# Half-0 feed-forward input path: staging of the transposed normalised blocks, the Winograd sums and their high/low split

A Trainium2 kernel in raw Bass, reviewed for correctness before it was run.

## The reference

~~~python
import numpy as np
import jax
import jax.numpy as jnp
def _softmax(x, axis=-1):
    return jax.nn.softmax(x, axis=axis)
def _gelu(x):
    return jax.nn.gelu(x, approximate=True)
def _silu(x):
    return jax.nn.silu(x)
def _sigmoid(x):
    return jax.nn.sigmoid(x)
def _layernorm(x, axis=-1, eps=1e-05):
    m = jnp.mean(x, axis=axis, keepdims=True)
    v = jnp.var(x, axis=axis, keepdims=True)
    return (x - m) / jnp.sqrt(v + eps)
def _scatter_add(tgt, idx, src, axis=0):
    return tgt.at[idx].add(src)
def _segment_sum(src, seg, n):
    return jax.ops.segment_sum(src, seg, n)
kernel_name = 'mk_flamingo_gated_d1_seqx_r4_cf50c5'
def setup_inputs(seed: int=0):
    np.random.seed(seed)
    _w = jnp.asarray
    def _rec_inputs():
        import jax
        import jax.numpy as jnp
        _rk = jax.random.key(seed)
        x = 7.22e-05 + 1 * jax.random.normal(jax.random.fold_in(_rk, 1), (8, 256, 512), jnp.float32)
        _lenS = 256 - jax.random.randint(jax.random.fold_in(_rk, 7), (8,), 0, max(1, 256 // 4) + 1, jnp.int32)
        _lenS2 = 256 - jax.random.randint(jax.random.fold_in(_rk, 8), (8,), 0, max(1, 256 // 4) + 1, jnp.int32)
        _ctx_2048P = jax.random.normal(jax.random.fold_in(_rk, 11), (8, 16, 512), jnp.float32)
        _ctx_2048c = jax.random.dirichlet(jax.random.fold_in(_rk, 511), 0.3 * jnp.ones((16,), jnp.float32), (8, 256))
        _ctx_2048t = jnp.einsum('bsk,bkd->bsd', _ctx_2048c, _ctx_2048P)
        _ctx_2048t = _ctx_2048t * jax.lax.rsqrt(jnp.mean(jnp.square(_ctx_2048t)) + 1e-12) * 0.953939
        ctx_2048 = 4.13588e-05 + 0.999923 * (_ctx_2048t + 0.3 * jax.random.normal(jax.random.fold_in(_rk, 611), (8, 256, 512), jnp.float32))
        _g = jax.random.normal(jax.random.fold_in(_rk, 9001), (2, 1), jnp.float32)
        _g = jnp.sign(_g) * jnp.maximum(jnp.abs(_g), 1.0) + (_g == 0) * 1.0
        g_xattn = _g[0]
        g_ffn = _g[1]
        return (x, ctx_2048, g_xattn, g_ffn)
    x, ctx_2048, g_xattn, g_ffn = _rec_inputs()
    def _L0_xattn_setup():
        import jax, jax.numpy as jnp
        import numpy as np
        import math
        EMBED = 512
        HEADS = 32
        GROUPS = 8
        GROUP_HEADS = HEADS // GROUPS
        HEAD_DIM = EMBED // HEADS
        B, S = (4, 256)
        key = jax.random.key(seed)
        ks = jax.random.split(key, 8)
        sc = 0.02
        return {'q': jax.random.normal(ks[0], (B, S, EMBED), jnp.float32), 'k': jax.random.normal(ks[1], (B, S, EMBED), jnp.float32), 'v': jax.random.normal(ks[2], (B, S, EMBED), jnp.float32), 'Wq': jax.random.normal(ks[3], (EMBED, EMBED), jnp.float32) * sc, 'Wk': jax.random.normal(ks[4], (GROUPS * HEAD_DIM, EMBED), jnp.float32) * sc, 'Wv': jax.random.normal(ks[5], (GROUPS * HEAD_DIM, EMBED), jnp.float32) * sc, 'Wfc': jax.random.normal(ks[6], (EMBED, EMBED), jnp.float32) * sc, 'bfc': jnp.zeros((EMBED,), jnp.float32)}
    _L0_xattn_all = _L0_xattn_setup()
    _L0_xattn_in = {k: v for k, v in _L0_xattn_all.items() if k in ('Wq', 'Wk', 'Wv', 'Wfc', 'bfc')}
    del _L0_xattn_all
    def _L0_ffn_setup():
        import jax, jax.numpy as jnp
        import numpy as np
        HIDDEN = 512
        INTER = 2048
        MOE_INTER = 256
        N_ROUTED = 8
        NUM_LOCAL = 8
        TOP_K = 2
        B, S = (4, 512)
        def _mlp(x, gw, uw, dw):
            g = x @ gw.T
            u = x @ uw.T
            return g * jax.nn.sigmoid(g) * u @ dw.T
        key = jax.random.key(seed)
        ks = jax.random.split(key, 8)
        std = 0.02
        return {'hidden_states': jax.random.normal(ks[0], (B, S, HIDDEN), jnp.float32), 'router_weight': jax.random.normal(ks[1], (N_ROUTED, HIDDEN), jnp.float32) * std, 'sh_gate': jax.random.normal(ks[2], (INTER, HIDDEN), jnp.float32) * std, 'sh_up': jax.random.normal(ks[3], (INTER, HIDDEN), jnp.float32) * std, 'sh_down': jax.random.normal(ks[4], (HIDDEN, INTER), jnp.float32) * std, 'r_gate': jax.random.normal(ks[5], (MOE_INTER, HIDDEN), jnp.float32) * std, 'r_up': jax.random.normal(ks[6], (MOE_INTER, HIDDEN), jnp.float32) * std, 'r_down': jax.random.normal(ks[7], (HIDDEN, MOE_INTER), jnp.float32) * std}
    _L0_ffn_all = _L0_ffn_setup()
    _L0_ffn_in = {k: v for k, v in _L0_ffn_all.items() if k in ('router_weight', 'sh_gate', 'sh_up', 'sh_down', 'r_gate', 'r_up', 'r_down')}
    del _L0_ffn_all
    return {'x': x, 'ctx_2048': ctx_2048, 'g_xattn': g_xattn, 'g_ffn': g_ffn, 'L0_xattn_Wq': _L0_xattn_in['Wq'], 'L0_xattn_Wk': _L0_xattn_in['Wk'], 'L0_xattn_Wv': _L0_xattn_in['Wv'], 'L0_xattn_Wfc': _L0_xattn_in['Wfc'], 'L0_xattn_bfc': _L0_xattn_in['bfc'], 'L0_ffn_router_weight': _L0_ffn_in['router_weight'], 'L0_ffn_sh_gate': _L0_ffn_in['sh_gate'], 'L0_ffn_sh_up': _L0_ffn_in['sh_up'], 'L0_ffn_sh_down': _L0_ffn_in['sh_down'], 'L0_ffn_r_gate': _L0_ffn_in['r_gate'], 'L0_ffn_r_up': _L0_ffn_in['r_up'], 'L0_ffn_r_down': _L0_ffn_in['r_down']}
def reference(x, ctx_2048, g_xattn, g_ffn, L0_xattn_Wq, L0_xattn_Wk, L0_xattn_Wv, L0_xattn_Wfc, L0_xattn_bfc, L0_ffn_router_weight, L0_ffn_sh_gate, L0_ffn_sh_up, L0_ffn_sh_down, L0_ffn_r_gate, L0_ffn_r_up, L0_ffn_r_down):
    import jax
    import jax.numpy as jnp
    def _L0_xattn_ref(q, k, v, Wq, Wk, Wv, Wfc, bfc):
        import jax, jax.numpy as jnp
        import numpy as np
        import math
        EMBED = 512
        HEADS = 32
        GROUPS = 8
        GROUP_HEADS = HEADS // GROUPS
        HEAD_DIM = EMBED // HEADS
        B, S = (4, 256)
        N, S_, _ = q.shape
        qh = (q @ Wq.T).reshape(N, S_, HEADS, HEAD_DIM).transpose(0, 2, 1, 3)
        kh = (k @ Wk.T).reshape(N, S_, GROUPS, HEAD_DIM).transpose(0, 2, 1, 3)
        vh = (v @ Wv.T).reshape(N, S_, GROUPS, HEAD_DIM).transpose(0, 2, 1, 3)
        kh = jnp.repeat(kh, GROUP_HEADS, axis=1)
        vh = jnp.repeat(vh, GROUP_HEADS, axis=1)
        score = jnp.einsum('bhqd,bhkd->bhqk', qh, kh) / math.sqrt(HEAD_DIM)
        attn = jax.nn.softmax(score, axis=-1)
        out = jnp.einsum('bhqk,bhkd->bhqd', attn, vh)
        out = out.transpose(0, 2, 1, 3).reshape(N, S_, EMBED)
        return out @ Wfc.T + bfc
    def _L0_ffn_ref(hidden_states, router_weight, sh_gate, sh_up, sh_down, r_gate, r_up, r_down):
        import jax, jax.numpy as jnp
        import numpy as np
        HIDDEN = 512
        INTER = 2048
        MOE_INTER = 256
        N_ROUTED = 8
        NUM_LOCAL = 8
        TOP_K = 2
        B, S = (4, 512)
        def _mlp(x, gw, uw, dw):
            g = x @ gw.T
            u = x @ uw.T
            return g * jax.nn.sigmoid(g) * u @ dw.T
        Bsz, Seq, H = hidden_states.shape
        x = hidden_states.reshape(-1, H)
        logits = x.astype(jnp.float32) @ router_weight.astype(jnp.float32).T
        topk_vals, topk_idx = jax.lax.top_k(logits, TOP_K)
        topk_w = jax.nn.softmax(topk_vals, axis=-1)
        slot_mask = (topk_idx < NUM_LOCAL).astype(topk_w.dtype)
        comb_w = jnp.sum(topk_w * slot_mask, axis=-1).astype(x.dtype)
        shared = _mlp(x, sh_gate, sh_up, sh_down)
        routed = _mlp(x, r_gate, r_up, r_down) * comb_w[:, None]
        return (shared + routed).reshape(Bsz, Seq, H)
    x = x + jnp.tanh(g_xattn[0]) * _L0_xattn_ref(_layernorm(x, axis=-1), ctx_2048, ctx_2048, L0_xattn_Wq, L0_xattn_Wk, L0_xattn_Wv, L0_xattn_Wfc, L0_xattn_bfc)
    x = x + jnp.tanh(g_ffn[0]) * _L0_ffn_ref(_layernorm(x, axis=-1), L0_ffn_router_weight, L0_ffn_sh_gate, L0_ffn_sh_up, L0_ffn_sh_down, L0_ffn_r_gate, L0_ffn_r_up, L0_ffn_r_down)
    return x
_drawn_inputs = setup_inputs
def setup_inputs(seed=0):
    import zlib
    import numpy as np
    out = dict(_drawn_inputs(seed))
    spreads = {'L0_xattn_bfc': (0.0, 0.1)}
    factors = {'L0_xattn_Wq': 8.0, 'L0_xattn_Wk': 8.0, 'L0_ffn_router_weight': 8.0}
    for name, (base, spread) in spreads.items():
        noise = np.random.default_rng([zlib.crc32(name.encode()), seed]).standard_normal(out[name].shape)
        drawn = base * np.exp(spread * noise) if base else spread * noise
        out[name] = jnp.asarray(drawn.astype(out[name].dtype))
    for name, factor in factors.items():
        out[name] = (out[name] * factor).astype(out[name].dtype)
    return out
~~~

## The kernel before

This version passed the check below.

Parts that the change does not touch are left out, as marked.

~~~python
import numpy as np
import concourse.bass as bass
from concourse import mybir
from contextlib import ExitStack
B, S, D = 8, 256, 512
HEADS, GROUPS, DH = 32, 8, 16
SHARED, ROUTED, EXPERTS = 2048, 256, 8
P = 128
T = B * S
DC = D // P
BLOCK = 2 * S
BLOCKS = T // BLOCK
TILES = BLOCK // P
HC = P // DH
CHUNKS = HEADS // HC
STEPS = 2 * CHUNKS
RH = HEADS // GROUPS
KV = GROUPS * DH
UNITS = 8
CONSTS = 2
SM = P // 2 + 1
MROW = SM
ST = MROW + 1
VW = 32
FBLOCKS = (SHARED + ROUTED) // P
PAIRS = FBLOCKS // 2
HALVES = 2
HTILES = T // P // HALVES
HTOK = T // HALVES
EPS = 1e-5
S1, S2, S3, S4, A11, A12, A22, A21 = range(8)
B22, B11, B21, T1, T2, T3, T4 = range(7)
TERMS = {1: (A11, B11), 2: (A12, B21), 3: (S4, B22), 4: (A22, T4), 5: (S1, T1), 6: (S2, T2), 7: (S3, T3)}
SLOT = 2 * P
def build(nc, x, ctxT, wq, wk, wv, wfc, bfc, g_x, g_f, w_gu, w_dn, w_r, out):
    f32, f32r = mybir.dt.float32, mybir.dt.float32r
    ALU, ACT, AX = mybir.AluOpType, mybir.ActivationFunctionType, mybir.AxisListType
    q_scr = nc.dram_tensor("q_scr", (2, BLOCKS, CHUNKS, P, BLOCK), f32, kind="Internal").ap()
    k_scr = nc.dram_tensor("k_scr", (2, BLOCKS, P, BLOCK), f32, kind="Internal").ap()
    with ExitStack() as ctx:
        def sem(name):
            return ctx.enter_context(nc.semaphore(name))
        def sb(name, shape, dt=f32, where=ctx):
            return where.enter_context(nc.sbuf_tensor(name, shape, dt))
# ... lines 45 to 99 left out
        wq_raw, wkv_raw = pflat[:, 0:DC * D], pflat[:, DC * D:DC * D + 2 * DC * KV]
        x7_h = sb("x7_h", [P, 7, 2, BLOCK], f32r)
        x7_l = sb("x7_l", [P, 7, 2, BLOCK], f32r)
        w_h0 = sb("w_h0", [P, 7, SLOT], f32r)
        w_l0 = sb("w_l0", [P, 7, SLOT], f32r)
        r1 = sb("r1", [P, BLOCK])
        raw1 = sb("raw1", [P, 8, SLOT])
        w_h1 = sb("w_h1", [P, 7, SLOT], f32r)
        w_l1 = sb("w_l1", [P, 7, SLOT], f32r)
        u2 = sb("u2", [P, BLOCK])
        u3 = sb("u3", [P, BLOCK])
# ... lines 111 to 117 left out
        dn_l = sb("dn_l", [P, 2, D], f32r)
        xs1 = sb("xs1", [P, TILES - 1, 8, SLOT])
        logT = sb("logT", [P, BLOCK])
        strips = sb("strips", [P, TILES, EXPERTS])
# ... lines 122 to 125 left out
        bank = [ctx.enter_context(nc.psum_tensor(f"bank{i}", [P, 512], f32)) for i in range(8)]
        STB, OTB, TPB, PJ = bank[2:4], bank[4], bank[5], bank[6:8]
        Y = bank[4:8]
# ... lines 129 to 148 left out
        v_cp, vt_tr, vt_cp = sem("v_cp"), sem("vt_tr"), sem("vt_cp")
        f_mm, f_add, ln2_stats, ln2_var = sem("f_mm"), sem("f_add"), sem("ln2_stats"), sem("ln2_var")
        sm_full, max_ok = sem("sm_full"), sem("max_ok")
        mt_tr, mt_cp = sem("mt_tr"), sem("mt_cp")
        st_full, exp_ok, pv_ok = sem("st_full"), sem("exp_ok"), sem("pv_ok")
        ob_ok, rden_ok, norm_ok, at_ok, a_hi, a_lo = (sem("ob_ok"), sem("rden_ok"), sem("norm_ok"), sem("at_ok"),
                                                      sem("a_hi"), sem("a_lo"))
        rs2_ok, nm2_ok = sem("rs2_ok"), sem("nm2_ok")
        xn2_ok, x2_tr, x2_cp, t_ok, x7_hi, x7_ok = (sem("xn2_ok"), sem("x2_tr"), sem("x2_cp"), sem("t_ok"), sem("x7_hi"),
                                                    sem("x7_ok"))
        sums, gu_hi, gu_ok, dn_hi, dn_ok = sem("sums"), sem("gu_hi"), sem("gu_ok"), sem("dn_hi"), sem("dn_ok")
        full = {k: sem(f"full{k}") for k in TERMS}
        r1_ok, u2_ok, u3_ok, s0_ok, s1_ok = sem("r1_ok"), sem("u2_ok"), sem("u3_ok"), sem("s0_ok"), sem("s1_ok")
        c22_ok, c21_ok, c12_ok = sem("c22_ok"), sem("c21_ok"), sem("c12_ok")
        hid_ok, h_hi, h_lo = [sem("hid0_ok"), sem("hid1_ok")], [sem("h_hi0"), sem("h_hi1")], [sem("h_lo0"), sem("h_lo1")]
        y_full, acc_ok = sem("y_full"), sem("acc_ok")
        wr_ok, lg_mm, lg_cp, lg_tr, lg_ok, top_ok, comb_ok, e_ok, order = (
            sem("wr_ok"), sem("lg_mm"), sem("lg_cp"), sem("lg_tr"), sem("lg_ok"), sem("top_ok"), sem("comb_ok"),
            sem("e_ok"), sem("order"))
        LOTS = (0, TILES, (BLOCKS - 1) * TILES, BLOCKS * TILES)
        def sm_banks(n):
            return 4 if isinstance(n, int) and n < 2 else 2
        def x_bank(tb, j):
            return bank[j] if isinstance(tb, int) and tb == 0 else PJ[j % 2]
        def split_unit(s):
            return 5 if s in (3, 6, 7) else 4
        def tile_at(half, k):
            return HTILES * half + k // 2 + 4 * (k % 2)
        def slot_of(half, j):
            return xs1[:, j - 1, :, :] if half and j else xs0[:, :, :]
        block = ctx.enter_context(nc.Block())
        def blocks(eng, body):
            body(0, True, False)
            with eng.Fori(1, BLOCKS - 1) as t:
                body(t, False, False)
            body(BLOCKS - 1, False, True)
        def pairs(eng, body):
            for half in range(HALVES):
                body(half, 0)
                with eng.Fori(1, PAIRS - 1) as m:
                    body(half, m)
                body(half, PAIRS - 1)
        X7_ORDER = (B11, T2, B21, T3, T1, T4, B22)
        LAST_BANK = (4, 5, 6, 7, 1, 0, 4, 5)
        LAST_ADDED = ((0, 1, 4, 5, 6, 7, 2, 3), tuple(range(HTILES)))
        def is_at(m, value):
            return isinstance(m, int) and m == value
        @block.sync
        def _(sp):
            def r(ap):
                return ap.bitcast(f32)
            def load_cx(tb, c):
                if not (isinstance(tb, int) and tb == 0 and c < 2):
                    sp.wait_ge(cx_split, DC * tb + c - 1)
                sp.dma_start(cx_raw[:, c % 2, :], ctxT[tb, c, :, :]).then_inc(in_cx[c % 2], 16)
            def write_q_high(tb, oc):
                sp.wait_ge(q_hi, CHUNKS * tb + oc + 1)
                sp.dma_start(q_scr[0, tb, oc, :, :], r(qx_h[:, oc % 2, :])).then_inc(q_wr[oc], 16)
            def write_q_low(tb, oc):
                sp.wait_ge(q_lo, CHUNKS * tb + oc + 1)
                sp.dma_start(q_scr[1, tb, oc, :, :], r(qx_l[:, oc % 2, :])).then_inc(q_wr[oc], 16)
            def read_q(tb, bb, c, n, fresh):
                if not fresh:
                    sp.wait_ge(st_full, UNITS * n)
                sp.wait_ge(q_wr[c], 32 * (tb + 1))
                for row, part in ((0, 0), (DH, 0), (2 * DH, 1)):
                    src = q_scr[part, tb, c, :, bb * S:(bb + 1) * S].rearrange("(h d) q -> d h q", d=DH)
                    sp.dma_start(r(q_st[row:row + DH, c, :, :]), src).then_inc(q_rd[c], 16)
            def write_k(tb):
# ... lines 218 to 221 left out
            def read_k(tb, bb):
                sp.wait_ge(k_wr, 32 * (tb + 1))
                for row, part in ((0, 0), (DH, 1), (2 * DH, 0)):
                    src = k_scr[part, tb, :, bb * S:(bb + 1) * S].rearrange("(g d) s -> d g s", d=DH)
                    sp.dma_start(r(k_st[row:row + DH, bb, :, :]), src).then_inc(k_rd[bb], 16)
            def put_max(n, slot):
# ... lines 228 to 315 left out
            def ahead(m, n):
                return (2 * m + n) % FBLOCKS if isinstance(m, int) else 2 * m + n
            def pair(half, m):
                M = PAIRS * half + m
# ... lines 320 to 341 left out
        def _(pool):
            g = nc.gpsimd
            def cx_low(tb, c):
                pool.wait_ge(cx_hi, DC * tb + c + 1)
                g.tensor_tensor(cx_l[:, c % 2, :], cx_raw[:, c % 2, :], cx_h[:, c % 2, :].bitcast(f32),
                                ALU.subtract).then_inc(cx_split, 1)
            def root(lot, a, b):
                g.tensor_scalar(rstd[:, lot, a:b], mv[:, lot, a:b, 1], EPS, 0.0, ALU.add, ALU.add).then_inc(var_ok, 1)
# ... lines 350 to 362 left out
                g.tensor_tensor(rstd[:, 0, a:b], rstd[:, 0, a:b], power[:, 0:b - a], ALU.pow).then_inc(rs_ok, 1)
            deviations(0)
            deviations(1)
            def add_bias(tb):
                pool.wait_ge(tb_ok, 1)
                for j in range(TILES):
                    pool.wait_ge(xn_ok, TILES * tb + j + 1)
                    tile = xa[:, bass.ds(TILES * tb + j, 1), :].rearrange("p a d -> p (a d)")
                    g.tensor_tensor(tile, tile, tbias[:, :], ALU.add).then_inc(xb_ok, 1)
            add_bias(0)
            def body(t, first, last):
                for s in range(STEPS):
                    n = STEPS * t + s
                    if last:
                        continue
                    if s in (1, 3):
                        cx_low(t + 1, s - 1)
                        cx_low(t + 1, s)
                    if first and s == 4:
                        deviations(2)
                    if s == 4:
                        add_bias(t + 1)
            blocks(pool, body)
            N = STEPS * BLOCKS
            def roots2(lot, a, b):
                pool.wait_ge(ln2_var, b)
                root(1, a, b)
                pool.wait_ge(var_ok, lot + len(LOTS))
                g.tensor_tensor(rstd[:, 1, a:b], rstd[:, 1, a:b], power[:, 0:b - a], ALU.pow).then_inc(rs2_ok, 1)
            def differences(k):
                at = xs0
                pool.wait_ge(x2_cp, 2 * k + 2)
                g.tensor_tensor(at[:, 1 + T1, :], at[:, 0, :], at[:, 1 + B11, :], ALU.subtract).then_inc(t_ok, 1)
                g.tensor_tensor(at[:, 1 + T3, :], at[:, 1 + B22, :], at[:, 0, :], ALU.subtract).then_inc(t_ok, 1)
                pool.wait_ge(t_ok, 4 * k + 1)
                g.tensor_tensor(at[:, 1 + T2, :], at[:, 1 + B22, :], at[:, 1 + T1, :], ALU.subtract).then_inc(t_ok, 1)
                pool.wait_ge(t_ok, 4 * k + 3)
                g.tensor_tensor(at[:, 1 + T4, :], at[:, 1 + B21, :], at[:, 1 + T2, :], ALU.subtract).then_inc(t_ok, 1)
            def split_x(j):
                if j == 0:
                    pool.wait_ge(q_pr, CHUNKS * BLOCKS)
                    pool.wait_ge(cx_used, DC * BLOCKS)
                    pool.wait_ge(k_wr, 32 * BLOCKS)
                    pool.wait_ge(v_cp, BLOCKS)
                sl = slice(j * P, (j + 1) * P)
                xs_v = xs0[:, 1:8, :].rearrange("p a (c q) -> p (a c) q", c=2)
                hi = x7_h[:, :, :, :].rearrange("p a c q -> p (a c) q")[:, :, sl]
                lo = x7_l[:, :, :, :].rearrange("p a c q -> p (a c) q")[:, :, sl]
                pool.wait_ge(t_ok, 4 * j + 4)
                g.tensor_copy(hi, xs_v).then_inc(x7_hi, 1)
                pool.wait_ge(x7_hi, j + 1)
                for part in (slice(0, 4), slice(4, 8), slice(8, 11), slice(11, 14)):
                    last = g.tensor_tensor(lo[:, part, :], xs_v[:, part, :], hi[:, part, :].bitcast(f32), ALU.subtract)
                last.then_inc(x7_ok, 1)
            def block_sums(G, f, after):
                w = raw[f]
                if after:
                    pool.wait_ge(gu_ok, G - 1)
                if isinstance(G, int):
                    pool.wait_ge(in_gu[f], 16 * (G // 2 + 1))
                else:
                    pool.wait_ge(in_gu[f], 8 * (G - f) + 16)
                g.tensor_tensor(w[:, S1, :], w[:, A21, :], w[:, A22, :], ALU.add).then_inc(sums, 1)
                g.tensor_tensor(w[:, S3, :], w[:, A11, :], w[:, A21, :], ALU.subtract).then_inc(sums, 1)
                pool.wait_ge(sums, 4 * G + 1)
                g.tensor_tensor(w[:, S2, :], w[:, S1, :], w[:, A11, :], ALU.subtract).then_inc(sums, 1)
                pool.wait_ge(sums, 4 * G + 3)
                g.tensor_tensor(w[:, S4, :], w[:, A12, :], w[:, S2, :], ALU.subtract).then_inc(sums, 1)
            def split_gu(G, f):
                if isinstance(G, int) and G < 2:
                    pool.wait_ge(st_full, UNITS * (N - 2) if G == 0 else UNITS * N)
                else:
                    pool.wait_ge(full[3], G - 1)
                pool.wait_ge(sums, 4 * G + 4)
                pool.sem_inc(pool_waits)
                g.tensor_copy(w_h[f][:, :, :], raw[f][:, 0:7, :]).then_inc(gu_hi, 1)
                pool.wait_ge(gu_hi, G + 1)
                for part in (slice(0, 2), slice(2, 4), slice(4, 6), slice(6, 7)) if is_at(G, 0) else (slice(0, 7),):
                    last = g.tensor_tensor(w_l[f][:, part, :], raw[f][:, part, :], w_h[f][:, part, :].bitcast(f32),
                                           ALU.subtract)
                last.then_inc(gu_ok, 1)
            def split_dn(G, f, M):
                pool.wait_ge(in_dn[f], 16 * M + 16)
                if not is_at(M, 0):
# ... lines 447 to 449 left out
                pool.wait_ge(dn_hi, G + 1)
                g.tensor_tensor(dn_l[:, f, :], dnraw[:, f, :], dn_h[:, f, :].bitcast(f32), ALU.subtract).then_inc(dn_ok, 1)
            roots2(0, 0, HTILES)
            block_sums(0, 0, False)
# ... lines 454 to 458 left out
            def pair(half, m):
                M = PAIRS * half + m
# ... lines 461 to 471 left out
                if half == 0 and is_at(m, PAIRS - 1):
                    pool.wait_ge(x7_ok, TILES + 8)
            pairs(pool, pair)
        @block.scalar
        def _(act):
            def copy(out, in_):
                return nc.scalar.activation(out, in_, ACT.Copy)
            def normalise(lot, i, to):
                tile = xa[:, bass.ds(i, 1), :].rearrange("p a d -> p (a d)")
                return nc.scalar.activation(to, tile, ACT.Identity,
                                            bias=nmr[:, lot, bass.ds(i, 1)], scale=rstd[:, lot, bass.ds(i, 1)])
            def xn_tile(tb, j):
                if not (isinstance(tb, int) and tb == 0):
                    act.wait_ge(x_tr, TILES * (tb - 1) + j + 1)
                if j == 0:
                    act.wait_ge(nm_ok, tb + 1 if isinstance(tb, int) and tb < 2 else len(LOTS) - 1)
                normalise(0, TILES * tb + j, xn[:, j, :]).then_inc(xn_ok, 1)
            def cx_high(tb, c):
                act.wait_ge(in_cx[c % 2], 16 * (2 * tb + c // 2 + 1))
# ... lines 491 to 499 left out
            def q_high(tb, oc):
                act.wait_ge(q_pr, CHUNKS * tb + oc + 1)
                if isinstance(tb, int) and tb == 0:
                    if oc >= 2:
                        act.wait_ge(q_wr[oc - 2], 32)
                else:
                    act.wait_ge(q_wr[(oc + 2) % 4], 32 * (tb + 1) if oc >= 2 else 32 * tb)
                copy(qx_h[:, oc % 2, :], PJ[(oc + 1) % 2][:, :]).then_inc(q_hi, 1)
            def k_high(tb):
# ... lines 509 to 528 left out
            def wq_high(half):
                act.wait_ge(in_wq, 16)
                w = slice(half * DC * D // 2, (half + 1) * DC * D // 2)
                copy(wq_h[:, :, :].rearrange("p c n -> p (c n)")[:, w], wq_raw[:, w]).then_inc(w_hi, 1)
            act.wait_ge(in_wkv, 32)
# ... lines 534 to 548 left out
            k_high(0)
            v_copy(0)
            act.wait_ge(in_vectors, 64)
            nc.scalar.activation(tgx[:, :], gates[:, 0:1], ACT.Tanh).then_inc(gate_ok, 1)
            nc.scalar.activation(tgf[:, :], gates[:, 1:2], ACT.Tanh).then_inc(gate_ok, 1)
            q_high(0, 0)
            q_high(0, 1)
            q_high(0, 2)
            m_copy(0)
            vt_copy(0, 0)
            act.wait_ge(in_wfc, 16)
            copy(wfc_h[:, :, :].rearrange("p c n -> p (c n)"), wfc_raw[:, :]).then_inc(w_hi, 1)
            q_high(0, 3)
            act.wait_ge(wq_ok, 2)
            act.wait_ge(wkv_ok, 1)
            def a_high(n, c, batch):
                act.wait_ge(at_ok, n + 1)
                last_batch = isinstance(batch, int) and batch == B - 1
                if isinstance(n, int) and n == 0:
                    act.wait_ge(wfc_ok, 1)
                if last_batch:
                    for oc in (2, 3):
                        act.wait_ge(q_wr[oc], 32 * BLOCKS)
                elif not (isinstance(batch, int) and batch == 0):
                    act.wait_ge(f_mm, 2 * batch)
                copy(a_split(True, last_batch)[:, c, :], aT[:, :]).then_inc(a_hi, 1)
            def x2_tile(half, k):
                if k == 0:
                    act.wait_ge(nm2_ok, half + 1)
                    act.wait_ge(x_tr, T // P)
                if half or k >= 4:
                    act.wait_ge(x2_tr, HTILES * half + k - 3)
                normalise(1, tile_at(half, k), xn[:, k % 4, :]).then_inc(xn2_ok, 1)
            def x2_copy(half, k, source):
                act.wait_ge(x2_tr, HTILES * half + k + 1)
                if half == 0 and k >= 2:
                    act.wait_ge(x7_ok, k // 2)
                if half == 1 and k < 2:
                    act.wait_ge(x7_ok, TILES)
                to = slot_of(half, k // 2)
                lot = to[:, 0:2, :] if k % 2 else to[:, 1 + B11:2 + B21, :]
                copy(lot.rearrange("p a k -> p (a k)"), source[:, :]).then_inc(x2_cp, 1)
            def body(t, first, last):
                nx = t + 1
                for s in range(STEPS):
                    n = STEPS * t + s
                    for u in range(UNITS):
                        p = u // 2
                        act.wait_ge(st_full, UNITS * n + u + 1)
                        if u % 2 == 0 and not (first and s == 0):
                            act.wait_ge(pv_ok, 4 * (n - 1) + p + 1)
                        nc.scalar.activation(probs[:, p, 2 * (u % 2):2 * (u % 2) + 2, :],
                                             STB[u % 2][:, :].rearrange("p (r q) -> p r q", r=2),
                                             ACT.Exp, scale=float(DH) ** -0.5).then_inc(exp_ok, 1)
                        if s == 0 and u == 2 and not last:
                            x_high(nx, 0)
                        if u == 2 and (not last or s + 1 < STEPS):
                            m_copy(n + 1)
                        if u == split_unit(s) and not (first and s == 0):
                            a_high(n - 1, (s - 1) % CHUNKS, 2 * t + (s - 1) // CHUNKS)
                        if s == 2 and u == 2:
                            vt_copy(t, 1)
                        if last and 1 <= s <= 4:
                            if u in (1, 3):
                                x2_tile(0, 2 * (s - 1) + u // 3)
                            if u == 6:
                                x2_copy(0, 2 * (s - 1), TPB)
                        if last and 2 <= s <= 5 and u == 0:
                            x2_copy(0, 2 * (s - 2) + 1, TPB)
                        if last:
# ... lines 619 to 647 left out
            def high(G, M, f, run):
                act.wait_ge(hid_ok[run], G + 1)
                if f == 0 and run == 0:
                    if is_at(M, 0):
                        act.wait_ge(f_mm, T // P)
                    else:
                        act.wait_ge(y_full, HTILES * M)
                copy(hT_h[:, f, run * BLOCK:(run + 1) * BLOCK], hid[run][:, :]).then_inc(h_hi[run], 1)
# ... lines 656 to 679 left out
            def x7_first_high():
                act.wait_ge(t_ok, 8 * TILES)
                act.wait_ge(full[3], FBLOCKS)
                hi = x7_h[:, :, :, :].rearrange("p a c q -> p (a c) q")[:, :, 0:P]
                copy(hi, xs0[:, 1:8, :].rearrange("p a (c q) -> p (a c) q", c=2)).then_inc(x7_hi, 1)
            def x7_rest_high(b, c):
                copy(x7_h[:, b, c, P:].rearrange("p (j q) -> p j q", q=P),
                     xs1[:, :, 1 + b, c * P:(c + 1) * P]).then_inc(x7_hi, 1)
            def pair(half, m):
                M = PAIRS * half + m
# ... lines 690 to 704 left out
        def _(dve):
# ... lines 706 to 710 left out
            def x_low(tb, j):
                dve.wait_ge(x_hi, TILES * tb + j + 1)
                sl = slice(j * P, (j + 1) * P)
                low(xnT_l[:, :, sl], x_bank(tb, j)[:, :].rearrange("p (c q) -> p c q", c=DC),
                    xnT_h[:, :, sl]).then_inc(x_lo, 1)
            def q_low(tb, oc):
                dve.wait_ge(q_hi, CHUNKS * tb + oc + 1)
# ... lines 718 to 773 left out
            v.tensor_tensor(wkv_l[:, :, :, :].rearrange("p a c n -> p (a c n)"), wkv_raw,
                            wkv_h[:, :, :, :].rearrange("p a c n -> p (a c n)").bitcast(f32),
                            ALU.subtract).then_inc(wkv_ok, 1)
            cx_low(0)
            cx_low(1)
# ... lines 779 to 884 left out
            N = STEPS * BLOCKS
# ... lines 886 to 888 left out
            a_low(N - 1, CHUNKS - 1, True)
            def add(out, psum, part):
                return v.tensor_tensor(out, psum[:, :], part[:, :], ALU.add)
            def h_low(G, f, run):
                dve.wait_ge(h_hi[run], G + 1)
                at = slice(run * BLOCK, (run + 1) * BLOCK)
                v.tensor_tensor(hT_l[:, f, at], hid[run][:, :], hT_h[:, f, at].bitcast(f32),
                                ALU.subtract).then_inc(h_lo[run], 1)
            def accumulate(half, M, j, source, routed):
                dve.wait_ge(y_full, HTILES * M + j + 1)
# ... lines 899 to 901 left out
            def differences(j):
# ... lines 903 to 905 left out
                dve.wait_ge(x2_cp, 2 * k + 2)
                v.tensor_tensor(at[:, 1 + T1, :], run1[:, 0:SLOT], at[:, 1 + B11, :], ALU.subtract).then_inc(t_ok, 1)
                v.tensor_tensor(at[:, 1 + T3, :], run1[:, SLOT:], at[:, 0, :], ALU.subtract).then_inc(t_ok, 1)
                dve.wait_ge(t_ok, 4 * k + 1)
                v.tensor_tensor(at[:, 1 + T2, :], run1[:, SLOT:], at[:, 1 + T1, :], ALU.subtract).then_inc(t_ok, 1)
                dve.wait_ge(t_ok, 4 * k + 3)
                v.tensor_tensor(at[:, 1 + T4, :], run0[:, SLOT:], at[:, 1 + T2, :], ALU.subtract).then_inc(t_ok, 1)
            def logits(half):
                dve.wait_ge(lg_mm, half + 1)
                v.tensor_copy(logT[:, :], bank[4][:, :]).then_inc(lg_cp, 1)
            def top_two(half):
# ... lines 917 to 927 left out
                dve.wait_ge(top_ok, HTILES * (half + 1))
                v.tensor_tensor(comb[:, 0, :], top[:, :, 1], top[:, :, 0], ALU.subtract).then_inc(comb_ok, 1)
            def weights(half):
                dve.wait_ge(e_ok, half + 1)
# ... lines 932 to 938 left out
            def quad(half, m, f):
                M = PAIRS * half + m
                G = 2 * M + f
# ... lines 942 to 990 left out
            def x7_first_low():
                dve.wait_ge(x7_hi, TILES + 1)
                hi = x7_h[:, :, :, :].rearrange("p a c q -> p (a c) q")[:, :, 0:P]
                lo = x7_l[:, :, :, :].rearrange("p a c q -> p (a c) q")[:, :, 0:P]
                v.tensor_tensor(lo, xs0[:, 1:8, :].rearrange("p a (c q) -> p (a c) q", c=2), hi.bitcast(f32),
                                ALU.subtract).then_inc(x7_ok, 1)
            def x7_rest_low(i, c):
                b = X7_ORDER[i]
                dve.wait_ge(x7_hi, TILES + 2 + 2 * i + c)
                hi = x7_h[:, b, c, P:].rearrange("p (j q) -> p j q", q=P)
                lo = x7_l[:, b, c, P:].rearrange("p (j q) -> p j q", q=P)
                v.tensor_tensor(lo, xs1[:, :, 1 + b, c * P:(c + 1) * P], hi.bitcast(f32), ALU.subtract).then_inc(x7_ok, 1)
            def pair(half, m):
                M = PAIRS * half + m
# ... lines 1005 to 1030 left out
        def _(pe):
            mm = nc.tensor.matmul
            N = STEPS * BLOCKS
            def three(out, a_h, a_l, b_h, b_l, start, stop, onto=False):
                mm(out, a_h, b_l, start=start, stop=False, skip_group_check=onto)
                mm(out, a_l, b_h, start=False, stop=False, skip_group_check=onto)
                return mm(out, a_h, b_h, start=False, stop=stop, skip_group_check=onto)
            def tr(out, in_):
                return nc.tensor.transpose(out, in_, ident[:, :])
            def x_job(tb, j):
                pe.wait_ge(xn_ok, TILES * tb + j + 1)
                for c in range(DC):
                    last = tr(x_bank(tb, j)[:, c * P:(c + 1) * P], xn[:, j, c * P:(c + 1) * P])
                last.then_inc(x_tr, 1)
            def q_part(tb, oc, c):
                if c == 0:
                    pe.wait_ge(x_lo, TILES * (tb + 1))
                w = slice(oc * P, (oc + 1) * P)
                last = three(PJ[(oc + 1) % 2][:, :], wq_h[:, c, w], wq_l[:, c, w], xnT_h[:, c, :], xnT_l[:, c, :],
                             c == 0, c == DC - 1)
                if c == DC - 1:
                    last.then_inc(q_pr, 1)
            def kv_part(tb, a, c):
# ... lines 1054 to 1056 left out
                if a == 1:
                    last.then_inc(cx_used, 1)
                elif c == DC - 1:
                    last.then_inc(k_pr, 1)
            def vt_job(tb, bb):
                pe.wait_ge(v_cp, tb + 1)
                for kt in range(S // P):
                    last = tr(PJ[(bb + 1) % 2][:, kt * P:(kt + 1) * P], vT[:, bb * S + kt * P:bb * S + (kt + 1) * P])
                last.then_inc(vt_tr, 1)
            def f_part(t, bb, qt, c, last_batch=False):
                if qt == 0:
                    pe.wait_ge(a_lo, STEPS * t + CHUNKS * bb + c + 1)
                w = slice(qt * P, (qt + 1) * P)
                a_h, a_l = a_split(True, last_batch), a_split(False, last_batch)
                last = three(PJ[qt][:, :], a_h[:, c, w], a_l[:, c, w], wfc_h[:, c, :], wfc_l[:, c, :],
# ... lines 1072 to 1076 left out
                banks = sm_banks(n)
                if not (isinstance(n, int) and n == 0 and u < banks):
                    pe.wait_ge(max_ok, UNITS * n + u + 1 - banks)
                for j in range(2):
                    h = g2 * RH + half * 2 + j
                    last = mm(bank[u % banks][:, j * S:(j + 1) * S], q_st[0:SM, c, h, qt * P:(qt + 1) * P],
                              k_st[0:SM, bb, 2 * c + g2, :], start=True, stop=True)
                last.then_inc(sm_full, 1)
            def st_unit(n, u, bb, c):
                g2, kt, half = u // 4, u // 2 % 2, u % 2
                if not (isinstance(n, int) and n == 0 and u < 2):
                    pe.wait_ge(exp_ok, UNITS * n + u - 1)
                h = g2 * RH + half * 2
                mm(STB[u % 2][:, :], k_st[0:ST, bb, 2 * c + g2, kt * P:(kt + 1) * P], q_st[0:ST, c, h:h + 2, :],
                   start=True, stop=True).then_inc(st_full, 1)
            def pv_unit(n, p, bb, c):
                g2, kt = p // 2, p % 2
                pe.wait_ge(exp_ok, UNITS * n + 2 * p + 2)
                if p == 0 and not (isinstance(n, int) and n == 0):
                    pe.wait_ge(ob_ok, n)
                for r in range(RH):
                    last = mm(OTB[32 * r:32 * r + VW, g2 * S:(g2 + 1) * S], vals[:, bb, kt, 2 * c + g2, :],
                              probs[:, p, r, :], start=kt == 0, stop=kt == 1)
                last.then_inc(pv_ok, 1)
            def mt_job(n, par):
                pe.wait_ge(max_ok, UNITS * n + UNITS)
                tr(TPB[0:16, 0:P], mcol[:, par, :]).then_inc(mt_tr, 1)
            def x2_job(half, k, to):
                pe.wait_ge(xn2_ok, HTILES * half + k + 1)
                for c in range(DC):
                    last = tr(to[:, c * P:(c + 1) * P], xn[:, k % 4, :][:, c * P:(c + 1) * P])
                last.then_inc(x2_tr, 1)
            pe.wait_ge(ident_ok, 1)
            pe.wait_ge(wkv_ok, 1)
            for c in range(DC):
                kv_part(0, 0, c)
                kv_part(0, 1, c)
                if c > 0:
                    x_job(0, c - 1)
            x_job(0, DC - 1)
            pe.wait_ge(wq_ok, 2)
            def q_job(oc, done, count):
                pe.wait_ge(done, count)
                for c in range(DC):
                    q_part(0, oc, c)
            q_job(0, v_cp, 1)
            q_job(1, k_lo, 1)
            q_job(2, q_lo, 1)
            pe.wait_ge(consts, CONSTS)
            pe.wait_ge(k_rd[0], 48)
            pe.wait_ge(q_rd[0], 48)
            for u in range(UNITS):
                sm_unit(0, u, 0, 0)
            mt_job(0, 0)
            pe.wait_ge(q_lo, 3)
            vt_job(0, 0)
            pe.wait_ge(q_rd[1], 48)
            for u in range(UNITS):
                sm_unit(1, u, 0, 1)
            q_job(3, q_lo, 2)
            def body(t, first, last):
                nx = t + 1
                for s in range(STEPS):
                    n = STEPS * t + s
                    bb, c = s // CHUNKS, s % CHUNKS
                    e = s + 2
                    te = t if e < STEPS else nx
                    be, ce = e % STEPS // CHUNKS, e % CHUNKS
                    look = not last or e < STEPS
                    for u in range(UNITS):
                        if look:
# ... lines 1148 to 1157 left out
                        if u == 5:
                            if c == 0:
                                pe.wait_ge(vt_cp, 2 * t + bb + 1)
                            for p in (0, 1):
                                pv_unit(n, p, bb, c)
                        if u == 2 and (not last or s + 1 < STEPS):
                            pe.wait_ge(mt_cp, n + 1)
                            if last and 2 <= s <= 5:
                                pe.wait_ge(x2_cp, 2 * (s - 1))
                            mt_job(n + 1, (s + 1) % 2)
                        part = u % 4
                        if s == 0 and not last:
                            if u == 1:
# ... lines 1171 to 1175 left out
                        if s == 0 and u >= 4 and not first:
                            if u == 4 and last:
                                pe.wait_ge(q_lo, CHUNKS * t + 4)
                            if u == 4 and not last:
                                pe.wait_ge(x_lo, TILES * nx + 1)
                            f_part(t - 1, 1, 0, part)
                        if s == 1 and u < 4 and not first:
                            if u == 0 and last:
                                pe.wait_ge(vt_cp, 2 * t + 1)
                            if u == 0 and not last:
                                pe.wait_ge(x_lo, TILES * nx + 2)
                            f_part(t - 1, 1, 1, part)
                        if s == 1 and u in (4, 6) and not last:
                            if first:
# ... lines 1190 to 1253 left out
            for p in (2, 3):
                pv_unit(N - 1, p, 1, CHUNKS - 1)
            def product(k, f, to, onto, turned=False):
                a, b = TERMS[k]
                if turned:
                    pe.wait_ge(x7_ok, TILES + 3 + 2 * X7_ORDER.index(b))
                for c in range(2):
                    w = slice(c * P, (c + 1) * P)
                    last = three(to[:, :], w_h[f][:, a, w], w_l[f][:, a, w], x7_h[:, b, c, :], x7_l[:, b, c, :],
                                 not onto and c == 0, c == 1, onto)
                last.then_inc(full[k], 1)
            def down_part(M, j, f, to):
                tok = slice(j * P, (j + 1) * P)
                last = three(to[:, :], hT_h[:, f, tok], hT_l[:, f, tok], dn_h[:, f, :], dn_l[:, f, :], f == 0, f == 1)
# ... lines 1268 to 1289 left out
            def down_last(half, M):
# ... lines 1291 to 1295 left out
                if half == 0:
                    pe.wait_ge(x2_cp, T // P - 2)
                    pe.wait_ge(t_ok, 8 * TILES - 4)
                for j in (4, 5, 0, 1, 2, 3):
                    if j == 2 and half == 0:
                        pe.wait_ge(x2_cp, T // P)
                        pe.wait_ge(t_ok, 8 * TILES)
                    if j < 4:
                        down_bank(M, j)
# ... lines 1305 to 1314 left out
            def logits(half):
# ... lines 1316 to 1318 left out
                else:
                    pe.wait_ge(x7_ok, TILES + 1 + 2 * len(X7_ORDER))
                    pe.wait_ge(acc_ok, HTILES * PAIRS - 3)
                for c in range(2):
# ... lines 1323 to 1336 left out
            def quad(half, m, f):
                M = PAIRS * half + m
                G = 2 * M + f
# ... lines 1340 to 1366 left out
                if half == 0 and is_at(m, PAIRS - 1) and f == 1:
                    pe.wait_ge(x2_cp, HTILES + 4)
                    pe.wait_ge(t_ok, 6 * TILES)
                    for k in range(4, HTILES):
                        x2_job(1, k, Y[k - 4])
# ... lines 1372 to 1385 left out
            def pair(half, m):
                if half == 0 and is_at(m, 0):
                    pe.wait_ge(x7_ok, TILES)
                quad(half, m, 0)
                quad(half, m, 1)
# ... lines 1391 to 1398 left out
_OUT = (B, S, D)
def kernel(**inputs):
# ... lines 1401 to 1427 left out
    args = {k: nc.dram_tensor(k, v.shape, mybir.dt.from_np(v.dtype), kind="ExternalInput").ap()
            for k, v in arrays.items()}
    out = nc.dram_tensor("out", (T, D), mybir.dt.float32, kind="ExternalOutput").ap()
# ... lines 1431 to 1434 left out
~~~

## The change

The change lets ACT copy the next pair of transposed tiles out of PSUM while Pool still forms and splits the previous pair. Odd pairs are staged in `xn[:, 2:4, :]` and even pairs in `xs0[:, 0:4, :]`, while the four Winograd sums stay in `xs0[:, 4:8, :]`. To free half of `xn`, half 0 normalises into two slots in place of four. The waits on `x7_ok` are relaxed by one pair to match.

~~~diff
--- before.py
+++ after.py
@@ -175,8 +175,12 @@
         def tile_at(half, k):
             return HTILES * half + k // 2 + 4 * (k % 2)
         def slot_of(half, j):
             return xs1[:, j - 1, :, :] if half and j else xs0[:, :, :]
+        def staged(j):
+            return xn[:, 2:4, :].rearrange("p a (b k) -> p (a b) k", k=SLOT) if j % 2 else xs0[:, 0:4, :]
+        def xn_slot(half, k):
+            return xn[:, k % 4 if half else k % 2, :]
         block = ctx.enter_context(nc.Block())
         def blocks(eng, body):
             body(0, True, False)
             with eng.Fori(1, BLOCKS - 1) as t:
@@ -389,32 +393,34 @@
                 root(1, a, b)
                 pool.wait_ge(var_ok, lot + len(LOTS))
                 g.tensor_tensor(rstd[:, 1, a:b], rstd[:, 1, a:b], power[:, 0:b - a], ALU.pow).then_inc(rs2_ok, 1)
             def differences(k):
-                at = xs0
+                at, b = xs0, staged(k)
                 pool.wait_ge(x2_cp, 2 * k + 2)
-                g.tensor_tensor(at[:, 1 + T1, :], at[:, 0, :], at[:, 1 + B11, :], ALU.subtract).then_inc(t_ok, 1)
-                g.tensor_tensor(at[:, 1 + T3, :], at[:, 1 + B22, :], at[:, 0, :], ALU.subtract).then_inc(t_ok, 1)
+                g.tensor_tensor(at[:, 1 + T1, :], b[:, 0, :], b[:, 1 + B11, :], ALU.subtract).then_inc(t_ok, 1)
+                g.tensor_tensor(at[:, 1 + T3, :], b[:, 1 + B22, :], b[:, 0, :], ALU.subtract).then_inc(t_ok, 1)
                 pool.wait_ge(t_ok, 4 * k + 1)
-                g.tensor_tensor(at[:, 1 + T2, :], at[:, 1 + B22, :], at[:, 1 + T1, :], ALU.subtract).then_inc(t_ok, 1)
+                g.tensor_tensor(at[:, 1 + T2, :], b[:, 1 + B22, :], at[:, 1 + T1, :], ALU.subtract).then_inc(t_ok, 1)
                 pool.wait_ge(t_ok, 4 * k + 3)
-                g.tensor_tensor(at[:, 1 + T4, :], at[:, 1 + B21, :], at[:, 1 + T2, :], ALU.subtract).then_inc(t_ok, 1)
+                g.tensor_tensor(at[:, 1 + T4, :], b[:, 1 + B21, :], at[:, 1 + T2, :], ALU.subtract).then_inc(t_ok, 1)
             def split_x(j):
                 if j == 0:
                     pool.wait_ge(q_pr, CHUNKS * BLOCKS)
                     pool.wait_ge(cx_used, DC * BLOCKS)
                     pool.wait_ge(k_wr, 32 * BLOCKS)
                     pool.wait_ge(v_cp, BLOCKS)
                 sl = slice(j * P, (j + 1) * P)
-                xs_v = xs0[:, 1:8, :].rearrange("p a (c q) -> p (a c) q", c=2)
-                hi = x7_h[:, :, :, :].rearrange("p a c q -> p (a c) q")[:, :, sl]
-                lo = x7_l[:, :, :, :].rearrange("p a c q -> p (a c) q")[:, :, sl]
+                blocks_v = staged(j)[:, 1:4, :].rearrange("p a (c q) -> p a c q", c=2)
+                sums_v = xs0[:, 4:8, :].rearrange("p a (c q) -> p a c q", c=2)
+                hi, lo = x7_h[:, :, :, sl], x7_l[:, :, :, sl]
                 pool.wait_ge(t_ok, 4 * j + 4)
-                g.tensor_copy(hi, xs_v).then_inc(x7_hi, 1)
+                g.tensor_copy(hi[:, 0:3], blocks_v)
+                g.tensor_copy(hi[:, 3:7], sums_v).then_inc(x7_hi, 1)
                 pool.wait_ge(x7_hi, j + 1)
-                for part in (slice(0, 4), slice(4, 8), slice(8, 11), slice(11, 14)):
-                    last = g.tensor_tensor(lo[:, part, :], xs_v[:, part, :], hi[:, part, :].bitcast(f32), ALU.subtract)
-                last.then_inc(x7_ok, 1)
+                g.tensor_tensor(lo[:, 0:2], blocks_v[:, 0:2], hi[:, 0:2].bitcast(f32), ALU.subtract)
+                g.tensor_tensor(lo[:, 2:3], blocks_v[:, 2:3], hi[:, 2:3].bitcast(f32), ALU.subtract)
+                g.tensor_tensor(lo[:, 3:5], sums_v[:, 0:2], hi[:, 3:5].bitcast(f32), ALU.subtract)
+                g.tensor_tensor(lo[:, 5:7], sums_v[:, 2:4], hi[:, 5:7].bitcast(f32), ALU.subtract).then_inc(x7_ok, 1)
             def block_sums(G, f, after):
                 w = raw[f]
                 if after:
                     pool.wait_ge(gu_ok, G - 1)
@@ -575,18 +581,20 @@
             def x2_tile(half, k):
                 if k == 0:
                     act.wait_ge(nm2_ok, half + 1)
                     act.wait_ge(x_tr, T // P)
-                if half or k >= 4:
-                    act.wait_ge(x2_tr, HTILES * half + k - 3)
-                normalise(1, tile_at(half, k), xn[:, k % 4, :]).then_inc(xn2_ok, 1)
+                if half:
+                    act.wait_ge(x2_tr, HTILES + k - 3)
+                elif k >= 2:
+                    act.wait_ge(x2_tr, k - 1)
+                if half and k == 0:
+                    act.wait_ge(x7_ok, TILES)
+                normalise(1, tile_at(half, k), xn_slot(half, k)).then_inc(xn2_ok, 1)
             def x2_copy(half, k, source):
                 act.wait_ge(x2_tr, HTILES * half + k + 1)
-                if half == 0 and k >= 2:
-                    act.wait_ge(x7_ok, k // 2)
-                if half == 1 and k < 2:
-                    act.wait_ge(x7_ok, TILES)
-                to = slot_of(half, k // 2)
+                if half == 0 and k >= 4:
+                    act.wait_ge(x7_ok, k // 2 - 1)
+                to = slot_of(half, k // 2) if half else staged(k // 2)
                 lot = to[:, 0:2, :] if k % 2 else to[:, 1 + B11:2 + B21, :]
                 copy(lot.rearrange("p a k -> p (a k)"), source[:, :]).then_inc(x2_cp, 1)
             def body(t, first, last):
                 nx = t + 1
@@ -1103,9 +1111,9 @@
                 tr(TPB[0:16, 0:P], mcol[:, par, :]).then_inc(mt_tr, 1)
             def x2_job(half, k, to):
                 pe.wait_ge(xn2_ok, HTILES * half + k + 1)
                 for c in range(DC):
-                    last = tr(to[:, c * P:(c + 1) * P], xn[:, k % 4, :][:, c * P:(c + 1) * P])
+                    last = tr(to[:, c * P:(c + 1) * P], xn_slot(half, k)[:, c * P:(c + 1) * P])
                 last.then_inc(x2_tr, 1)
             pe.wait_ge(ident_ok, 1)
             pe.wait_ge(wkv_ok, 1)
             for c in range(DC):
~~~

## The check

The check is the build for the chip, then a run in the instruction-level simulator with its race detector on. The run must end, and the outputs must be finite and agree with the reference within bounds. The ways it can end:

A. it passes
B. a data race: two accesses to the same memory (SBUF, PSUM or DRAM) that nothing orders, a PSUM bank conflict among them
C. a semaphore race: a wait that different increments can meet, or an increment or clear that is not ordered with a wait and can change what the wait sees
D. deadlock or hang: instructions wait on each other for ever, whether the build finds the cycle, the simulator stops, or the run times out
E. NaN or inf turns up in an output or on the way
F. wrong values: finite, but they differ from the reference by more than the check allows
G. a read of memory that was never written or still holds another tile's data, or an access out of bounds
H. the build refuses the kernel: no space, an operand or instruction that the hardware rules do not allow, or a check of the builder such as low-precision accumulation
I. the chip stops the program with an error

## The review, before the run

**Staging buffers, half 0.** ACT writes `staged(k // 2)`; Pool reads it in `differences` and `split_x`.
- Pairs 0 and 2 share `xs0[:, 0:4]`; pairs 1 and 3 share `xn[:, 2:4]`.
- The reuse wait is `act.wait_ge(x7_ok, k // 2 - 1)` for `k >= 4`. Copies 4 and 5 wait for 1, so `split_x(0)` is done. Copies 6 and 7 wait for 2, so `split_x(1)` is done. Both are exact.
- First use of `xn[:, 2:4]` follows `act.wait_ge(x_tr, T // P)` in `x2_tile(0, 0)`, so all 16 attention transposes have read it.

**`xn` slots 0 and 1, half 0.** Tile k waits for `x2_tr >= k - 1`, which is job k-2, the last reader of slot `k % 2`. PE uses the same `xn_slot`. In ACT order, copies k-2 have already waited for the same count: copy 0 at s=1 u=6 precedes tile 2 at s=2 u=1, and copy 1 at s=2 u=0 precedes tile 3 at u=3. No new cycle arises.

**Crossing into half 1.** Tile 0 waits for `x2_tr >= HTILES - 3`, which is 5, yet slot 0 was last read by job 6 (count 7). This looks short. However, ACT has already passed `x2_copy(0, 7)`, which waits for 8, and the new `act.wait_ge(x7_ok, TILES)` also implies it through `x2_cp >= 8`.
- That same wait covers slots 2 and 3 and `xs0`, because half-1 copies follow tile 0 in ACT order.
- DVE's half-1 sums into `xs0[:, 4:8]` wait on `x2_cp`, so they follow as well.
- The wait cannot hang: `split_x(3)` needs only `x2_cp` 8, reached at s=5, and PE needs `x7_ok` 4 before its first pair anyway.

**Counts.** `x7_hi` and `x7_ok` still rise once per `split_x`, and `t_ok` four times per pair. The first `tensor_copy` has no increment, but the second has one and is waited for. The old four-part subtract already relied on the last increment covering the earlier Pool instructions.

**Sums in `xs0[:, 4:8]`: least trusted.** These have a single buffer, written by `differences(k + 1)` after `split_x(k)` has read them, both on Pool.
- Formerly ACT's wait for `x7_ok` fed `x2_cp`, so a semaphore chain ordered the two. Now `differences(1)` waits for `x2_cp >= 4`, which implies nothing about `x7_ok`, and `differences(2)` gets only `x7_ok >= 1`.
- The subtract of `sums_v[:, 2:4]` reads slots 6 and 7. T1 (slot 4) and T3 (slot 6) come next with only program order between.
- This is a write after a read on one in-order engine. The operation is elementwise on the same partitions, so each Q7 core meets both instructions in order. The Trainium skill's GPSIMD page warns of reads of what another core wrote, which is not this case.
- Write after write is closed by `pool.wait_ge(t_ok, 4 * j + 4)`, and the copy's reads by `x7_hi`. Only the last subtracts are open. `block_sums` does wait on Pool's own `gu_ok` in a similar place, so a strict detector would report this as a race.

**Same-engine reads after writes.** T1 to T2, T2 to T4, T4 to the copies, and the copies to the subtracts each keep a wait.

**Layout.** `xn[:, 2:4, :]` with k=256 gives [P, 4, 256]; rows 0 to 3 are B12, B22, B11, B21, as in `xs0`. `blocks_v` is [P, 3, 2, 128] into x7 rows 0 to 2, and `sums_v` is [P, 4, 2, 128] into rows 3 to 6. The parts 0:2, 2:3, 3:5 and 5:7 cover all seven.

**Operand rules.** The `tensor_tensor` operands now have three free dimensions, which fits the three-dimensional patterns the Trainium skill gives for that instruction in its DVE scalar-operand page. `hi` is still written as f32r, so rounding and numerics are unchanged.

**Uninitialised reads.** Each pair's four rows are written by its even and odd copies before `x2_cp >= 2 * k + 2`, so none were found.

Chances: A 66, B 22, C 2, D 3, E 0.5, F 2, G 1, H 3, I 0.5.

Forecast: A

## The result

The version failed with a data race.

~~~text
RaceCondition: Single-core race (core 0)
WRITE(xs0) without proper synchronization with prior op READ(xs0) which is Pool instruction #59, but this WRITE is only synchronized with Pool instructions through #56.
Prior Instruction I-823 :  PL TensorTensor out=[dt.float32r@x7_l_set+3072:[[7168, 128], [512, 4], [1, 128]]] in=[dt.float32@xs0_set+1024:[[2048, 128], [1, 512]], dt.float32@x7_h_set+3072:[[7168, 128], [512, 4], [1, 128]]] op=AluOpType.subtract 
Current Instruction I-826 :  PL TensorTensor wait:S[x2_cp]>=4 out=[dt.float32@xs0_set+1024:[[2048, 128], [1, 256]]] in=[dt.float32@xn_set+1024:[[2048, 128], [1, 256]], dt.float32@xn_set+1536:[[2048, 128], [1, 256]]] op=AluOpType.subtract  update:S[t_ok]++1
~~~

## The repair

A later version passed the same check. Against the failing version:

~~~diff
--- before.py
+++ after.py
@@ -390,18 +390,20 @@
             N = STEPS * BLOCKS
             def roots2(lot, a, b):
                 pool.wait_ge(ln2_var, b)
                 root(1, a, b)
                 pool.wait_ge(var_ok, lot + len(LOTS))
                 g.tensor_tensor(rstd[:, 1, a:b], rstd[:, 1, a:b], power[:, 0:b - a], ALU.pow).then_inc(rs2_ok, 1)
             def differences(k):
                 at, b = xs0, staged(k)
                 pool.wait_ge(x2_cp, 2 * k + 2)
+                if k > 0:
+                    pool.wait_ge(x7_ok, k)
                 g.tensor_tensor(at[:, 1 + T1, :], b[:, 0, :], b[:, 1 + B11, :], ALU.subtract).then_inc(t_ok, 1)
                 g.tensor_tensor(at[:, 1 + T3, :], b[:, 1 + B22, :], b[:, 0, :], ALU.subtract).then_inc(t_ok, 1)
                 pool.wait_ge(t_ok, 4 * k + 1)
                 g.tensor_tensor(at[:, 1 + T2, :], b[:, 1 + B22, :], at[:, 1 + T1, :], ALU.subtract).then_inc(t_ok, 1)
                 pool.wait_ge(t_ok, 4 * k + 3)
                 g.tensor_tensor(at[:, 1 + T4, :], b[:, 1 + B21, :], at[:, 1 + T2, :], ALU.subtract).then_inc(t_ok, 1)
             def split_x(j):
                 if j == 0:
                     pool.wait_ge(q_pr, CHUNKS * BLOCKS)
~~~

## Why

**The fault.** `xs0[:, 4:8, :]` is a single buffer for the four Winograd sums. `split_x(k)` reads it in its two last subtracts, and `differences(k + 1)` then overwrites it. Both run on Pool, and after the change no semaphore orders the first overwrites after those subtracts.

**What ordered them before.** `x2_copy` had, for half 0 and `k >= 2`, `act.wait_ge(x7_ok, k // 2)`. Copies 2 and 3 therefore waited for `x7_ok >= 1`, the completion of `split_x(0)`. `differences(1)` opens with `pool.wait_ge(x2_cp, 2 * k + 2)`, that is `x2_cp >= 4`, which needs copies 2 and 3. Pool was thus ordered after its own earlier subtracts by way of ACT.

**What the change removed.** The wait became `if half == 0 and k >= 4:` with `act.wait_ge(x7_ok, k // 2 - 1)`. That is right for the staged rows, which now alternate between two buffers. The sums stayed in one buffer and lost their ordering. Copies 2 and 3 wait for no `x7_ok` at all, so `x2_cp >= 4` says nothing about `split_x(0)`.

**The message, counted out.**
- `xs0` has 8 slots of 256 elements, so offset 1024 is slot 4.
- The prior instruction writes `x7_l` at 3072, which is row 3, column 0. It reads 512 elements of `xs0` from slot 4. That is `lo[:, 3:5]` from `sums_v[:, 0:2]` in `split_x(0)`.
- The current instruction waits for `x2_cp>=4`, so k is 1. It reads `xn` at 1024 and 1536, which are rows 0 and 2 of `staged(1)`, and writes slot 4, which is `1 + T1`.
- Pool's latest wait on its own work is `pool.wait_ge(x7_hi, j + 1)`, which covers `split_x(0)` through its second `tensor_copy`. If that copy is #56, the subtracts are #57 to #60 and `lo[:, 3:5]` is #59. This matches "READ(xs0) which is Pool instruction #59" and "only synchronized with Pool instructions through #56".

By the same arithmetic T3 (slot 6) meets the read in #60. Pairs 2 and 3 are short as well: `x2_cp >= 6` and `x2_cp >= 8` give `x7_ok >= 1` and `>= 2`, one less than needed. The message shows only the first collision; the others are not run.

**The repair.** It adds to `differences`:

`if k > 0:` / `pool.wait_ge(x7_ok, k)`

`x7_ok` rises once per `split_x`, on its last subtract. The value k means that `split_x(0)` to `split_x(k - 1)` are complete, including every read of slots 4 to 7. The guard leaves out k = 0, which no split precedes. The wait cannot block itself: those splits stand earlier in Pool's own stream.

This is a true ordering by completion, not a way round the detector. It keeps ACT's early copies, since only Pool waits. It is the whole repair, and the version with it passes.

**What the repair left alone.** `xn_slot`, the staging in `xn[:, 2:4, :]`, the new waits in `x2_tile`, the relaxed ACT wait itself and the reshaped split all stand unchanged in the passing version. The relaxed wait exposed the fault but did not have to be restored.

**Not settled.** The runs do not show whether any value was ever wrong in the failing version. They also do not show what the added wait costs in time.

## On a chip

Probably only the checker objects, but no run on a chip is shown. The Trainium skill's GPSIMD Engine Reference says that a Q7 core serves the same 16 partitions in every instruction and starts the next one as soon as it finishes its share of the last; the hazard it measures is a read of what a different core wrote. Here each core would overwrite only bytes it has itself already read, though the page does not treat this write-after-read case by name.

## The review in hindsight

The review found the fault and chose another letter. It named the sums in `xs0[:, 4:8]` as least trusted, saw that the path from `x7_ok` through `x2_cp` was gone, gave the right counts for pairs 1 and 2, and wrote that "Only the last subtracts are open".

The step that went wrong was to rest the forecast on "This is a write after a read on one in-order engine", which is true of the code but does not settle the check. It argued from what the Q7 cores would do, while the check is a race detector that counts synchronisation. That the detector accepts Pool's program order for such a pair was assumed without checking. The review's own later remark went the other way: "a strict detector would report this as a race".

The code gave reason to believe that remark. `block_sums` has, under `if after:`, `pool.wait_ge(gu_ok, G - 1)` before it overwrites sums in `raw[f]`, which Pool's own subtract in `split_gu` reads. That is the same hazard on the same engine, and there the code has a wait. In the earlier version the matching order for `xs0` came free through ACT, so the version that passed was no evidence that program order suffices.

## What to carry to other kernels

When a wait is relaxed because one buffer became two, list every buffer that wait ordered, including those it ordered through a second engine. A buffer that stayed single needs a wait or an explicit drain of its own unless another semaphore chain still orders it.
Under this race detector, program order on Pool does not order a write after an earlier Pool read of the same bytes; between the two there must be a wait on a completion semaphore or an explicit drain. Find the engine's last wait on its own work, direct or through another engine, and count which instructions it covers.
